# A change to a kernel

A Trainium2 kernel in raw Bass. Each change is traced through the code before it is run; then its result is given, and at the end why.

## The inputs

From the reference program:

~~~python
kernel_name = 'mk_prb_d1_jaxref_r8_8d8976'
~~~

The reference program's inputs, by name, type and shape:

~~~text
L0_attn_x: float32 [16, 256, 128]
L0_attn_Wq: float32 [1024, 128]
L0_attn_Wk: float32 [1024, 128]
L0_attn_Wv: float32 [1024, 128]
L0_attn_Wa: float32 [1024, 128]
L0_attn_ba: float32 [1024]
L0_attn_Wb: float32 [16, 128]
L0_attn_bb: float32 [16]
L0_attn_Wg: float32 [16, 128]
L0_attn_bg: float32 [16]
L0_attn_WaR: float32 [1024, 128]
L0_attn_baR: float32 [1024]
L0_attn_Wo: float32 [128, 1024]
L0_attn_ln_w: float32 [128]
L0_attn_ln_b: float32 [128]
L0_ffn_w1_w: float32 [512, 128]
L0_ffn_w1_s: float32 [512]
L0_ffn_w2_w: float32 [512, 128]
L0_ffn_w2_s: float32 [512]
L0_ffn_h1_w: float32 [512, 512]
L0_ffn_h1_s: float32 [512]
L0_ffn_h2_w: float32 [512, 512]
L0_ffn_h2_s: float32 [512]
L0_ffn_w3_w: float32 [128, 512]
L0_ffn_w3_s: float32 [128]
~~~

## The kernel

This version passes the check below. Parts that the changes do not touch are left out, as marked.

~~~python
import math
from contextlib import ExitStack
import numpy as np
import concourse.bass as bass
from concourse import mybir
F32 = mybir.dt.float32
I32 = mybir.dt.int32
ALU = mybir.AluOpType
ACT = mybir.ActivationFunctionType
AX = mybir.AxisListType
P = 128
B, T, DM = 16, 256, 128
H, DH = 16, 64
DI = H * DH
HID = 512
NBLK = B * T // P
QD = H // 4
NQ = B * QD
LAST = NQ - 1
C = 64
NCH = T // C
SUB = 32
MID = SUB // 2 - 1
BASE = 16
NM = 2 * NCH * 2
RING = 4
EPS = 1e-5
NORM_MIN2 = 1e-24
NORM_SHIFT = 20
EXP_MAX = 180.0
FFN_TOK = 512
GROUPS = B * T // FFN_TOK
LANE_STEPS = 2 * (BASE - 1) + 1
OPS = 6
LANE_W = BASE * SUB
LANE_RUN = LANE_W - BASE
WCOLS = 5 * 256
KF_S, QF_S, KP_S, KF_R, QF_R = range(5)
M_ID, M_BD, M_TRI, M_Z0, M_Z1 = 0, 128, 256, 448, 480
NCONST = 512
SEMAPHORES = {
# ... lines 42 to 60 left out
    "e_rel": "decays from the anchor", "e_k": "decays to the anchor", "e_full": "decays from the chunk's begin, and of the chunk",
    "kdiag": "K^ of the own half", "kfar": "K^ of the first half for the second",
    "kk": "k's operands", "kp": "k's operands of the predictions", "qq": "q's operands", "kf": "k against the state", "ea1": "one over S's gate", "kfull": "operands against the state",
    "kend": "k decayed to the chunk's end", "kT_ps": "turned in PSUM (2)", "kT_sb": "turned in SBUF (2)",
    "pr_ps": "products in PSUM (6 a quad)", "pr_sb": "masked in SBUF (6 a quad)", "n_sb": "N times beta or gamma (2 a quad)",
    "n_out": "N's diagonal blocks in DRAM (8 DMAs a quad)", "n_in": "one block a lane (2 DMAs)",
# ... lines 67 to 89 left out
def delta_rule_layer(nc, x, win, woT, wbg_in, bbg_in, nb_in, lnw, lnb,
                     w1T, w2T, h1T, h2T, w3T, s1, s2, sh1, sh2, s3, consts, out):
    ctx = ExitStack()
    with ctx:
        def sb(name, cols, dt=F32, rows=P):
            return ctx.enter_context(nc.sbuf_tensor(name, [rows, cols], dt))
        bank = [ctx.enter_context(nc.psum_tensor(f"bank{i}", [P, 512], F32)) for i in range(8)]
        s = {name: ctx.enter_context(nc.semaphore(name)) for name in SEMAPHORES}
# ... lines 98 to 107 left out
        def v3(ap, a):
            return ap.rearrange("p (a c) -> p a c", a=a)
        def v4(ap, a, b):
            return ap.rearrange("p (a b c) -> p a b c", a=a, b=b)
        block = ctx.enter_context(nc.Block())
        with ExitStack() as pa:
            def sa(name, cols):
                return pa.enter_context(nc.sbuf_tensor(name, [P, cols], F32))
# ... lines 116 to 132 left out
        with ExitStack() as pb:
            def sbb(name, cols, rows=P):
                return pb.enter_context(nc.sbuf_tensor(name, [rows, cols], F32))
            def ring(name, n, cols):
                return [sbb(f"{name}{i}", cols) for i in range(n)]
# ... lines 138 to 148 left out
            erel = sbb("erel", 4 * T)
            ek = sbb("ek", 4 * T + 2 * T + NM)
            efull = sbb("efull", 4 * (T - C))
            Kt = sbb("Kt", NM * 96)
            kend = sbb("kend", 4 * (T - C))
            kq = sbb("kq", 5 * 2 * T)
            KQF = ring("KQF", RING, 5 * 2 * (T - C))
# ... lines 156 to 158 left out
            AS = ring("AS", 3, NCH * 2 * 3 * C)
            AR = ring("AR", 3, NCH * 2 * 2 * C)
# ... lines 161 to 164 left out
            XF = sbb("XF", NM * C)
# ... lines 166 to 177 left out
        n_dram = nc.dram_tensor("n_dram", (2, 4, NM, SUB, SUB), F32).ap()
        x_dram = nc.dram_tensor("x_dram", (2, 4, NM, SUB, SUB), F32).ap()
        PA0, PA1, PR0, PR1, IV, SB, RB, OB = bank
        hd = [slice(h * DH, (h + 1) * DH) for h in range(2)]
        def kqf(n, kind, p, c):
            o = (kind * 2 + p) * (T - C) + (c - 1) * C
            return KQF[n % RING][:, o:o + C]
        def prod(n, y, c, p, kind):
            o = ((c * 2 + p) * (3 - y) + kind) * C
            return (AS, AR)[y][n % 3][:, o:o + C]
        def zf(n, y, c, p):
            m = y * 2 * NCH + c * 2 + p
            return Zf[n % 2][:, m * C:(m + 1) * C]
        def pc(t, p):
            return t[:, p * DH:(p + 1) * DH]
        def on(n):
            return 0 <= n <= LAST
        def need(eng, name, value):
            if value > 0:
                eng.wait_ge(s[name], value)
        @block.sync
        def _(sp):
# ... lines 200 to 217 left out
            def load_weights(n):
                need(sp, "v_ps", n)
                sp.dma_start(wt[:, :], win[(n // B) * P:(n // B + 1) * P, :]).then_inc(s["w_loaded"], 16)
            def load_wo(n):
                need(sp, "out_ps", n)
                sp.dma_start(v3(wo[:, :], 2), woT[(n // B) * 2 * P:(n // B + 1) * 2 * P, :].rearrange("(p r) m -> r p m", p=2)).then_inc(s["wo_loaded"], 16)
# ... lines 224 to 240 left out
            def blocks_out(n, y):
                need(sp, "n_sb", 2 * n + y + 1)
                if y == 0:
                    need(sp, "n_in", (n - 1) * 2 * 16)
                for e in range(4):
                    quad, cols = slice(e * SUB, (e + 1) * SUB), slice(e % 2 * SUB, (e % 2 + 1) * SUB)
                    src = (AS, AR)[y][n % 3][quad, :].rearrange("p (m k t) -> p m k t", m=2 * NCH, t=C)[:, :, 0, cols]
                    sp.dma_start(n_dram[n % 2, e, y * 2 * NCH:(y + 1) * 2 * NCH].rearrange("m s t -> s m t"), src).then_inc(s["n_out"], 16)
            def lanes_in(n):
                need(sp, "n_out", (n + 1) * 8 * 16)
                need(sp, "lane_step", n * LANE_STEPS)
                half_lanes = 4 * NM
                for j in range(2):
                    run = slice(j * (LANE_W + BASE), j * (LANE_W + BASE) + LANE_RUN)
                    sp.dma_start(lane_n[j * half_lanes:(j + 1) * half_lanes, 0:LANE_RUN],
                                 n_dram[n % 2].rearrange("e m s t -> (e m) (s t)")[:, run]).then_inc(s["n_in"], 16)
            def store(n):
                b = n % B
                need(sp, "acc_add", n + 1)
                sp.dma_start(out[b * T:(b + 1) * T, :].rearrange("(n p) m -> p n m", p=P), v3(acc[:, b * T:(b + 1) * T], 2)).then_inc(s["stored"], 16)
            def body(k):
                if on(k + 1):
                    lanes_out(k + 1)
                if on(k + 2):
                    blocks_out(k + 2, 0)
                    blocks_out(k + 2, 1)
                    lanes_in(k + 2)
                if on(k + 4) and (k + 4) % B == 0:
                    load_weights(k + 4)
                if on(k) and k % B == 0:
                    load_wo(k)
                if on(k - 1) and k - 1 >= (QD - 1) * B:
                    store(k - 1)
# ... lines 274 to 278 left out
        def _(pe):
# ... lines 280 to 329 left out
            def xh(n):
                return xhT[:, (n % B) * T:(n % B + 1) * T]
            def wcol(kind, p):
                return wt[:, kind * 256 + p * P:kind * 256 + (p + 1) * P]
            def project_kq(n):
                need(pe, "w_loaded", (n // B + 1) * 16)
                need(pe, "kT_sb", 2 * (n - 1))
                need(pe, "kn", n)
                need(pe, "vt_sb", n)
                for p in range(2):
                    ins = pe.matmul(PA0[:, p * T:(p + 1) * T], wcol(1, p), xh(n), start=True, stop=True)
                ins.then_inc(s["k_ps"], 1)
                for p in range(2):
                    ins = pe.matmul(PA1[:, p * T:(p + 1) * T], wcol(0, p), xh(n), start=True, stop=True)
                ins.then_inc(s["q_ps"], 1)
            def project_a(n):
                need(pe, "q_sb", n + 1)
                for p in range(2):
                    ins = pe.matmul(PA1[:, p * T:(p + 1) * T], wcol(2, p), xh(n), start=True, stop=True)
                ins.then_inc(s["a_ps"], 1)
            def norms(n):
                need(pe, "k_sq", n + 1)
                need(pe, "er_sb", n + 1)
                pe.matmul(PA1[:, :], cst[:, M_BD:M_BD + P], ksq[:, :], start=True, stop=True).then_inc(s["n2_ps"], 1)
            def project_r(n):
                need(pe, "ea_sb", n + 1)
                for p in range(2):
                    ins = pe.matmul(PA1[:, p * T:(p + 1) * T], wcol(3, p), xh(n), start=True, stop=True)
                ins.then_inc(s["r_ps"], 1)
            def project_v(n):
                need(pe, "n2_cl", n + 1)
                for c in range(NCH):
                    for h in range(2):
                        ins = pe.matmul(PA1[hd[h], c * P:(c + 1) * P], xh(n)[:, c * C:(c + 1) * C], wt[:, 4 * 256 + h * P:4 * 256 + (h + 1) * P],
                                        start=True, stop=True)
                ins.then_inc(s["v_ps"], 1)
            def turn_kend(n):
                need(pe, "kend", n + 1)
                need(pe, "kn", min(n + 2, NQ))
                need(pe, "vt_sb", min(n + 2, NQ))
                for y in range(2):
                    for m in range(6):
                        for h in range(2):
                            ins = pe.matmul((PA0, PA1)[y][hd[h], m * DH:(m + 1) * DH], kend[hd[h], (y * 6 + m) * C:(y * 6 + m + 1) * C],
                                            ident[hd[h], hd[h]], start=True, stop=True)
                    ins.then_inc(s["kT_ps"], 1)
            def products(n, g):
                y, chunks = (0, (g,)) if g < NCH else (1, (2 * (g - NCH), 2 * (g - NCH) + 1))
                kinds, kq_first = (3, 0) if y == 0 else (2, 3)
                dst = (PR0, PR1)[g % 2]
                need(pe, "kp", n + 1)
                need(pe, "qq", n + 1)
                need(pe, "kdiag", n + 1)
                need(pe, "kfar", n + 1)
                need(pe, "pr_sb", OPS * n + g - 1)
                for ci, c in enumerate(chunks):
                    for p in range(2):
                        m = (y * 2 + p) * NCH + c
                        o = (ci * 2 + p) * kinds * C
                        for i in range(2):
                            for h in range(2):
                                rhs = v3(kq[hd[h], :], 5)[:, kq_first:kq_first + kinds, p * T + c * C + i * SUB:p * T + c * C + (i + 1) * SUB]
                                ins = pe.matmul(v3(dst[hd[h], o:o + kinds * C], kinds)[:, :, i * SUB:(i + 1) * SUB],
                                                Kt[hd[h], m * 96 + i * SUB:m * 96 + i * SUB + C], rhs, start=True, stop=True)
                ins.then_inc(s["pr_ps"], 1)
            def level0_nx(n):
# ... lines 396 to 399 left out
                for y in range(2):
                    for c in range(NCH):
                        for p in range(2):
                            m = y * 2 * NCH + c * 2 + p
                            for h in range(2):
                                ins = pe.matmul(IV[hd[h], m * SUB:(m + 1) * SUB], prod(n, y, c, p, 0)[hd[h], :],
                                                v4(XF[hd[h], :], NM, 2)[:, m, :, 0:BASE], start=True, stop=True)
                ins.then_inc(s["nx0"], 1)
            def level0_zd(n):
                need(pe, "p0_sb", n + 1)
                need(pe, "zt", n + 1)
                for m in range(NM):
                    for h in range(2):
                        ins = pe.matmul(IV[hd[h], m * SUB:(m + 1) * SUB], P0[hd[h], m * C:(m + 1) * C],
                                        v4(Zf[n % 2][hd[h], :], NM, 2)[:, m, :, BASE:], start=True, stop=True)
                ins.then_inc(s["zd0"], 1)
            def level1_nx(n):
                need(pe, "xc", n + 1)
                for y in range(2):
                    for c in range(NCH):
                        for p in range(2):
                            m = y * 2 * NCH + c * 2 + p
                            for h in range(2):
                                r, t = slice(h * C, h * C + SUB), slice(h * C + SUB, (h + 1) * C)
                                ins = pe.matmul(IV[t, m * SUB:(m + 1) * SUB], prod(n, y, c, p, 0)[r, SUB:C], Xc[r, m * SUB:(m + 1) * SUB],
                                                start=True, stop=True)
                ins.then_inc(s["nx1"], 1)
            def level1_zd(n):
                need(pe, "p1_sb", n + 1)
                for m in range(NM):
                    for h in range(2):
                        r, t = slice(h * C, h * C + SUB), slice(h * C + SUB, (h + 1) * C)
                        ins = pe.matmul(IV[r, m * SUB:(m + 1) * SUB], P1[t, m * SUB:(m + 1) * SUB], Zf[n % 2][t, m * C + SUB:(m + 1) * C],
                                        start=True, stop=True)
                ins.then_inc(s["zd1"], 1)
            def s_w(n, c):
                need(pe, "ss_sb", 3 * n + c)
                need(pe, "r_sb", 4 * n + c)
                need(pe, "kfull", n + 1)
                for p in range(2):
                    for h in range(2):
                        ins = pe.matmul(pc(SB, p)[hd[h], :], kqf(n, KF_S, p, c)[hd[h], :], pc(Sst[c % 2], p)[hd[h], :], start=True, stop=True)
                ins.then_inc(s["sw_ps"], 1)
# ... lines 443 to 455 left out
            def s_s(n, c):
                need(pe, "sy_sb", 4 * n + c + 1)
                need(pe, "kT_sb", 2 * n + 2)
                for p in range(2):
                    for h in range(2):
                        o = (p * 3 + c) * C
                        ins = pe.matmul(SB[hd[h], 2 * P + p * DH:2 * P + (p + 1) * DH], kendT[n % 3][hd[h], o:o + C], pc(yS[c % 2], p)[hd[h], :],
                                        start=True, stop=True)
                ins.then_inc(s["ss_ps"], 1)
            def s_o(n, c):
                need(pe, "sy_sb", 4 * n + c + 1)
                if c == 0:
                    need(pe, "o_sb", n)
                for p in range(2):
                    for h in range(2):
                        o = OB[hd[h], c * P + p * C:c * P + (p + 1) * C]
                        pe.matmul(o, pc(yS[c % 2], p)[hd[h], :], prod(n, 0, c, p, 1)[hd[h], :], start=(c == 0 and p == 0), stop=False, skip_group_check=True)
                    if c:
                        for h in range(2):
                            o = OB[hd[h], c * P + p * C:c * P + (p + 1) * C]
                            pe.matmul(o, pc(Sst[c % 2], p)[hd[h], :], kqf(n, QF_S, p, c)[hd[h], :], start=False, stop=False, skip_group_check=True)
            def s_p(n, c):
                need(pe, "sy_sb", 4 * n + c + 1)
                need(pe, "ss_sb", 3 * n + min(c + 1, 3))
                for p in range(2):
                    for h in range(2):
                        o = SB[hd[h], 3 * P + p * DH:3 * P + (p + 1) * DH]
                        ins = pe.matmul(o, prod(n, 0, c, p, 2)[hd[h], :], pc(yS[c % 2], p)[hd[h], :], start=True, stop=(c == 0), skip_group_check=True)
                    if c:
                        for h in range(2):
                            o = SB[hd[h], 3 * P + p * DH:3 * P + (p + 1) * DH]
                            ins = pe.matmul(o, kqf(n, KP_S, p, c)[hd[h], :], pc(Sst[c % 2], p)[hd[h], :], start=False, stop=True, skip_group_check=True)
                ins.then_inc(s["sp_ps"], 1)
            def r_w(n, c):
                need(pe, "rs_sb", 3 * n + c)
                need(pe, "ry_sb", 4 * n + c)
                need(pe, "kfull", n + 1)
                for p in range(2):
                    for h in range(2):
                        ins = pe.matmul(pc(RB, p)[hd[h], :], kqf(n, KF_R, p, c)[hd[h], :], pc(Rst[c % 2], p)[hd[h], :], start=True, stop=True)
                ins.then_inc(s["rw_ps"], 1)
            def r_y(n, c):
                if c:
                    need(pe, "rw_sb", 3 * n + c)
                    w = wR[c % 2]
                else:
                    need(pe, "r_sb", 4 * n + 1)
                    need(pe, "ry_sb", 4 * n)
                    w = rS[0]
                for p in range(2):
                    for h in range(2):
                        ins = pe.matmul(RB[hd[h], P + p * DH:P + (p + 1) * DH], zf(n, 1, c, p)[hd[h], :], pc(w, p)[hd[h], :], start=True, stop=True)
                ins.then_inc(s["ry_ps"], 1)
            def r_s(n, c):
                need(pe, "ry_sb", 4 * n + c + 1)
                need(pe, "kT_sb", 2 * n + 2)
                for p in range(2):
                    for h in range(2):
                        o = (6 + p * 3 + c) * C
                        ins = pe.matmul(RB[hd[h], 2 * P + p * DH:2 * P + (p + 1) * DH], kendT[n % 3][hd[h], o:o + C], pc(yR[c % 2], p)[hd[h], :],
                                        start=True, stop=True)
                ins.then_inc(s["rs_ps"], 1)
            def r_o(n, c):
                need(pe, "ry_sb", 4 * n + c + 1)
                for p in range(2):
                    for h in range(2):
                        o = OB[hd[h], c * P + p * C:c * P + (p + 1) * C]
                        ins = pe.matmul(o, pc(yR[c % 2], p)[hd[h], :], prod(n, 1, c, p, 1)[hd[h], :], start=False, stop=(c == 0), skip_group_check=True)
                    if c:
                        for h in range(2):
                            o = OB[hd[h], c * P + p * C:c * P + (p + 1) * C]
                            ins = pe.matmul(o, pc(Rst[c % 2], p)[hd[h], :], kqf(n, QF_R, p, c)[hd[h], :], start=False, stop=True, skip_group_check=True)
                if c == 3:
                    ins.then_inc(s["o_ps"], 1)
            def project_out(n):
                need(pe, "o_sb", n + 1)
                need(pe, "wo_loaded", (n // B + 1) * 16)
                need(pe, "z1", min(n + 2, NQ))
                need(pe, "acc_add", n)
                for b in range(2):
                    for p in range(2):
                        ins = pe.matmul(IV[:, b * DM:(b + 1) * DM], oS[:, p * T + b * P:p * T + (b + 1) * P], wo[:, p * DM:(p + 1) * DM],
                                        start=(p == 0), stop=(p == 1))
                ins.then_inc(s["out_ps"], 1)
# ... lines 540 to 625 left out
        def _(dve):
            chain = [0]
            def link(ins):
                chain[0] += 1
                ins.then_inc(s["dve_link"], 1)
                dve.wait_ge(s["dve_link"], chain[0])
            def n3(t):
                return t[:, :].rearrange("p (n m) -> p n m", n=NBLK)
            def bc(col, n=DM):
                return col.unsqueeze(2).to_broadcast([P, NBLK, n])
            dve.memset(small[:, 0:1], 1.0)
            dve.memset(small[:, 1:2], 0.5 * NORM_SHIFT * math.log(2.0))
# ... lines 638 to 640 left out
            for i, (src, cen, dst) in enumerate(((xa, xc, xc), (xc, sq, sq))):
                link(dve.tensor_reduce(mean, n3(src), axis=AX.X, op=ALU.add))
                link(dve.tensor_scalar(mean, mean, 1.0 / DM, None, ALU.mult))
                dve.tensor_tensor(n3(cen), n3(src), bc(mean), ALU.subtract).then_inc(s["x_ready"], 1)
                dve.wait_ge(s["x_ready"], i + 1)
                dve.wait_ge(s["xc_sq"], i + 1)
                tmp = sq if i == 0 else acc
                link(dve.tensor_reduce(var, n3(tmp), axis=AX.X, op=ALU.add))
                dve.tensor_scalar(var, var, 1.0 / DM, None, ALU.mult).then_inc(s["stat_ready"], 1)
                dve.wait_ge(s["rstd_sq"], i + 1)
                link(dve.reciprocal(rstd, std))
                dve.tensor_tensor(n3(dst), n3(cen), bc(rstd), ALU.mult).then_inc(s["xn_ready"] if i == 0 else s["norm_done"], 1)
                dve.wait_ge(s["xn_ready"] if i == 0 else s["norm_done"], 1)
            dve.tensor_tensor(acc[:, :], xa[:, :], xc[:, :], ALU.add).then_inc(s["acc_init"], 1)
            dve.wait_ge(s["ld_small"], 16 * 6)
            dve.tensor_scalar(nba[:, :], nba[:, :], -1.0, None, ALU.mult).then_inc(s["nba"], 1)
            dve.wait_ge(s["bg_ps"], 2)
            for n in range(2):
                dve.tensor_tensor(v3(bsum[:, n * 512:(n + 1) * 512], 32), v3(bank[n][:, :], 32),
                                  bbg[:, :].unsqueeze(1).to_broadcast([P, 32, 4 * QD]), ALU.add).then_inc(s["bg_add"], 1)
            dve.wait_ge(s["acc_init"], 1)
            dve.wait_ge(s["ld_ffn"], 16 * 10)
            dve.drain().then_inc(s["ffn_added"], 1)
            with dve.Fori(0, GROUPS) as gi:
                for o in range(4):
                    dve.wait_ge(s["silu_sb"], gi * 4 + o + 1)
                    dve.scalar_tensor_tensor(out=hA[:, o * FFN_TOK:(o + 1) * FFN_TOK], in0=bank[2 * (o % 2) + 1][:, :], scalar=sc[:, 4 + o:5 + o],
                                             in1=silu[:, o * FFN_TOK:(o + 1) * FFN_TOK], op0=ALU.mult, op1=ALU.mult).then_inc(s["h1_sb"], 1)
                dve.wait_ge(s["down_ps"], gi + 1)
                dve.tensor_tensor(v3(dn[:, :], 4), v3(bank[4][:, :], 4), s3b[:, :].unsqueeze(1).to_broadcast([P, 4, DM]), ALU.mult).then_inc(s["down_used"], 1)
                dve.wait_ge(s["down_used"], gi + 1)
                av = acc[:, bass.ds(gi * FFN_TOK, FFN_TOK)]
# ... lines 673 to 684 left out
            def clamp_s(n):
                need(dve, "ea_sb", n + 1)
                dve.tensor_scalar(ea[:, 0:2 * T], ea[:, 0:2 * T], EXP_MAX, None, ALU.min).then_inc(s["cl_s"], 1)
            def clamp_r(n):
                need(dve, "er_sb", n + 1)
                dve.tensor_scalar(ea[:, 2 * T:], ea[:, 2 * T:], EXP_MAX, None, ALU.min).then_inc(s["cl_r"], 1)
            def clamp_norms(n):
                need(dve, "n2_ps", n + 1)
                need(dve, "kn", n)
                dve.tensor_scalar(n2[:, :], PA1[:, :], NORM_MIN2, None, ALU.max).then_inc(s["n2_cl"], 1)
            def norm_k(n):
                need(dve, "rn_sb", n + 1)
                need(dve, "kfull", n)
                need(dve, "kfar", n)
                dve.tensor_tensor(kn[:, :], PA0[:, :], n2[:, :], ALU.mult).then_inc(s["kn"], 1)
            def running_sums(n, y):
                need(dve, ("ls_sb", "lr_sb")[y], n + 1)
                if y == 0:
                    need(dve, "e_full", n)
                    need(dve, "dfar", n)
                o = slice(y * 2 * T, (y + 1) * 2 * T)
                dve.tensor_tensor_scan(cum[:, o], rst[:, :], dk[:, o], 0.0, ALU.mult, ALU.add).then_inc(s["cum"], 1)
            def from_anchors(n):
                need(dve, "cum", 2 * n + 2)
                cv = cum[:, :].rearrange("p (g t) -> p g t", t=SUB)
                dve.tensor_tensor(dk[:, 0:4 * T].rearrange("p (g t) -> p g t", t=SUB), cv,
                                  cv[:, :, MID:MID + 1].to_broadcast([P, 2 * NM, SUB]), ALU.subtract).then_inc(s["dm"], 1)
            def both(t):
                return t[:, :].unsqueeze(1).to_broadcast([P, 2, 2 * T])
            def scale_blocks(n, y):
                need(dve, "pr_sb", OPS * n + (NCH, OPS)[y])
                nv = (AS, AR)[y][n % 3][:, :].rearrange("p (c r k t) -> p c r k t", c=NCH, r=2, t=C)[:, :, :, 0, :]
                bv = betas[:, n * NM + y * 8:n * NM + y * 8 + 8].rearrange("p (r c) -> p c r", r=2).unsqueeze(3).to_broadcast([P, NCH, 2, C])
                dve.tensor_tensor(nv, nv, bv, ALU.mult).then_inc(s["n_sb"], 1)
            def own_half(n):
                need(dve, "e_k", n + 1)
                need(dve, "kn", n + 1)
                need(dve, "pr_ps", OPS * n)
                need(dve, "kend", n)
                for y in range(2):
                    ins = dve.tensor_tensor(v4(Kt[:, y * 8 * 96:(y + 1) * 8 * 96], 8, 3)[:, :, 0:3:2, :], v4(ek[:, y * 2 * T:(y + 1) * 2 * T], 8, 2), v4(kn[:, :], 8, 2), ALU.mult)
                ins.then_inc(s["kdiag"], 1)
            def operands_k(n):
                need(dve, "e_rel", n + 1)
                need(dve, "kn", n + 1)
                need(dve, "pr_ps", OPS * n)
                dve.tensor_tensor(v3(kq[:, :], 5)[:, 0:4:3, :], v3(erel[:, :], 2), both(kn), ALU.mult).then_inc(s["kk"], 1)
            def operands_q(n):
                need(dve, "e_rel", n + 1)
                need(dve, "q_sb", n + 1)
                need(dve, "pr_ps", OPS * n)
                dve.tensor_tensor(v3(kq[:, :], 5)[:, 1:5:3, :], v3(erel[:, :], 2), both(q), ALU.mult).then_inc(s["qq"], 1)
            def operands_prev(n):
                need(dve, "kk", n + 1)
                kv = v3(kq[:, :], 5)
                dve.scalar_tensor_tensor(out=kv[:, 2], in0=ea[:, 0:2 * T], scalar=1.0, in1=kv[:, 0], op0=ALU.add, op1=ALU.mult).then_inc(s["kp"], 1)
            def mask_products(n, g):
                need(dve, "pr_ps", OPS * n + g + 1)
                src = (PR0, PR1)[g % 2]
                if g < NCH:
                    dst, kinds, reps = AS[n % 3][:, g * 6 * C:(g + 1) * 6 * C], 3, 2
                else:
                    dst, kinds, reps = AR[n % 3][:, (g - NCH) * 8 * C:(g - NCH + 1) * 8 * C], 2, 4
                mask = cst[:, M_TRI:M_TRI + kinds * C].bitcast(I32).unsqueeze(1).to_broadcast([P, reps, kinds * C])
                dve.copy_predicated(v3(dst, reps), mask, v3(src[:, 0:reps * kinds * C], reps)).then_inc(s["pr_sb"], 1)
            def turn_inverse(n):
                need(dve, "x_in", (n + 1) * 4 * 16)
                need(dve, "ry_ps", 4 * (n - 1))
                dve.transpose(Zf[n % 2][:, :], XF[:, :]).then_inc(s["zt"], 1)
            def level0(n):
                need(dve, "zd0", n + 1)
                need(dve, "zt", n + 1)
                mask = v3(cst[:, M_Z0:M_Z0 + SUB].bitcast(I32), 2).unsqueeze(1).to_broadcast([P, NM, 2, BASE])
                src = v4(IV[:, :], NM, 2)
                zv = Zf[n % 2][:, :].rearrange("p (m i e t) -> p m i e t", m=NM, i=2, e=2)[:, :, :, 1, :]
                dve.copy_predicated(zv, mask, src).then_inc(s["z0"], 1)
            def turn_level0(n):
                need(dve, "z0", n + 1)
                need(dve, "nx1", n)
                dve.transpose(v3(Xc[:, :], NM), v3(Zf[n % 2][:, :], NM)[:, :, 0:SUB]).then_inc(s["xc"], 1)
            def level1(n):
                need(dve, "zd1", n + 1)
                mask = cst[:, M_Z1:M_Z1 + SUB].bitcast(I32).unsqueeze(1).to_broadcast([P, NM, SUB])
                dve.copy_predicated(v3(Zf[n % 2][:, :], NM)[:, :, SUB:], mask, v3(IV[:, :], NM)).then_inc(s["z1"], 1)
            def s_right(n, c):
                need(dve, "sw_ps", 3 * n + c)
                dve.tensor_tensor(wS[c % 2][:, :], vt[n % RING][:, c * P:(c + 1) * P], SB[:, 0:P], ALU.subtract).then_inc(s["sw_sb"], 1)
            def s_state(n, c):
                need(dve, "ss_ps", 3 * n + c + 1)
                if c == 0:
                    dve.tensor_copy(Sst[1][:, :], SB[:, 2 * P:3 * P]).then_inc(s["ss_sb"], 1)
                else:
                    need(dve, "ss_sb", 3 * n + c)
                    need(dve, "e_full", n + 1)
                    for p in range(2):
                        ins = dve.scalar_tensor_tensor(out=pc(Sst[(c + 1) % 2], p), in0=pc(Sst[c % 2], p), scalar=dec[n % RING][:, p * NCH + c:p * NCH + c + 1],
                                                       in1=SB[:, 2 * P + p * DH:2 * P + (p + 1) * DH], op0=ALU.mult, op1=ALU.add)
                    ins.then_inc(s["ss_sb"], 1)
            def s_clip(n, c):
                need(dve, "sp_ps", 4 * n + c + 1)
                left = SB[:, 3 * P:4 * P]
                dve.tensor_tensor(left, vt[n % RING][:, c * P:(c + 1) * P], left, ALU.subtract).then_inc(s["sr_sub"], 1)
                need(dve, "sr_sub", 4 * n + c + 1)
                dve.tensor_scalar(rS[c % 2][:, :], left, 1.0, -1.0, ALU.min, ALU.max).then_inc(s["r_sb"], 1)
            def r_right(n, c):
                need(dve, "rw_ps", 3 * n + c)
                need(dve, "r_sb", 4 * n + c + 1)
                dve.tensor_tensor(wR[c % 2][:, :], rS[c % 2][:, :], RB[:, 0:P], ALU.subtract).then_inc(s["rw_sb"], 1)
            def r_state(n, c):
                need(dve, "rs_ps", 3 * n + c + 1)
                if c == 0:
                    dve.tensor_copy(Rst[1][:, :], RB[:, 2 * P:3 * P]).then_inc(s["rs_sb"], 1)
                else:
                    need(dve, "rs_sb", 3 * n + c)
                    need(dve, "e_full", n + 1)
                    for p in range(2):
                        o = (2 + p) * NCH + c
                        ins = dve.scalar_tensor_tensor(out=pc(Rst[(c + 1) % 2], p), in0=pc(Rst[c % 2], p), scalar=dec[n % RING][:, o:o + 1],
                                                       in1=RB[:, 2 * P + p * DH:2 * P + (p + 1) * DH], op0=ALU.mult, op1=ALU.add)
                    ins.then_inc(s["rs_sb"], 1)
            def s_solved(n, c):
                need(dve, "sy_ps", 4 * n + c + 1)
                bv = betas[:, n * NM + 0 + c:n * NM + 0 + c + 5:4]
                dve.tensor_tensor(v3(yS[c % 2][:, :], 2), v3(SB[:, P:2 * P], 2), bv.unsqueeze(2).to_broadcast([P, 2, DH]), ALU.mult).then_inc(s["sy_sb"], 1)
            def r_solved(n, c):
                need(dve, "ry_ps", 4 * n + c + 1)
                bv = betas[:, n * NM + 8 + c:n * NM + 8 + c + 5:4]
                dve.tensor_tensor(v3(yR[c % 2][:, :], 2), v3(RB[:, P:2 * P], 2), bv.unsqueeze(2).to_broadcast([P, 2, DH]), ALU.mult).then_inc(s["ry_sb"], 1)
            def add_out(n):
                need(dve, "out_ps", n + 1)
                need(dve, "acc_add", n)
                t = acc[:, (n % B) * T:(n % B + 1) * T]
                dve.tensor_tensor(t, t, IV[:, 0:T], ALU.add).then_inc(s["acc_add"], 1)
            def body(k):
                a, b, l, d, e = on(k + 3), on(k + 2), on(k + 1), on(k), on(k - 1)
                if d:
                    s_solved(k, 0)
                if b:
                    mask_products(k + 2, 0)
                if d:
                    s_state(k, 0)
                if a:
                    clamp_s(k + 3)
                if b:
                    mask_products(k + 2, 1)
                if d:
                    s_clip(k, 0)
                if a:
                    clamp_r(k + 3)
                if b:
                    mask_products(k + 2, 2)
                if d:
                    s_right(k, 1)
                    r_solved(k, 0)
                if b:
                    mask_products(k + 2, 3)
                    scale_blocks(k + 2, 0)
                if d:
                    s_solved(k, 1)
                if a:
                    running_sums(k + 3, 0)
                    clamp_norms(k + 3)
                if d:
                    r_state(k, 0)
                if a:
                    running_sums(k + 3, 1)
                if b:
                    mask_products(k + 2, 4)
                if d:
                    s_state(k, 1)
                if b:
                    mask_products(k + 2, 5)
                    scale_blocks(k + 2, 1)
                if a:
                    from_anchors(k + 3)
                if d:
                    s_clip(k, 1)
                    r_right(k, 1)
                if a:
                    norm_k(k + 3)
                if e:
                    add_out(k - 1)
                if d:
                    s_right(k, 2)
                    r_solved(k, 1)
                if l:
                    turn_inverse(k + 1)
                if d:
                    s_solved(k, 2)
                    r_state(k, 1)
                    s_state(k, 2)
                if a:
                    own_half(k + 3)
                if d:
                    s_clip(k, 2)
                    r_right(k, 2)
                if a:
                    operands_k(k + 3)
                if l:
                    level0(k + 1)
                    turn_level0(k + 1)
                if d:
                    s_right(k, 3)
                    r_solved(k, 2)
                if a:
                    operands_q(k + 3)
                if d:
                    s_solved(k, 3)
                    r_state(k, 2)
                if a:
                    operands_prev(k + 3)
                if d:
                    s_clip(k, 3)
                    r_right(k, 3)
                if l:
                    level1(k + 1)
                if d:
                    r_solved(k, 3)
            for k in range(-3, LAST + 2):
                body(k)
        @block.gpsimd
        def _(pool):
            def far(n):
                need(pool, "cum", 2 * n + 2)
                need(pool, "e_k", n)
                cm = v3(cum[:, :], NM)
                anchor = cm[:, :, SUB + MID:SUB + MID + 1]
                pool.tensor_tensor(v3(dk[:, 4 * T:6 * T], NM), cm[:, :, 0:SUB], anchor.to_broadcast([P, NM, SUB]), ALU.subtract)
                pool.tensor_tensor(v3(dk[:, 6 * T:], NM), anchor, cm[:, :, C - 1:C], ALU.subtract).then_inc(s["dfar"], 1)
            def against_state(n):
                r = n % RING
                need(pool, "e_full", n + 1)
                need(pool, "kn", n + 1)
                need(pool, "q_sb", n + 1)
                need(pool, "o_ps", n - RING + 1)
                kv = v4(KQF[r][:, :], 5, 2)
                ef = v4(efull[:, :], 2, 2)
                def late(t):
                    return v3(t[:, :], 2)[:, :, C:].unsqueeze(1).to_broadcast([P, 2, 2, T - C])
                pool.tensor_tensor(kv[:, KF_S:KF_R + 1:3], ef, late(kn), ALU.mult).then_inc(s["kf"], 1)
                pool.tensor_tensor(kv[:, QF_S:QF_R + 1:3], ef, late(q), ALU.mult)
                need(pool, "kf", n + 1)
                need(pool, "ea1", n + 1)
                pool.tensor_tensor(kv[:, KP_S], v3(ea1[:, :], 2), kv[:, KF_S], ALU.mult).then_inc(s["kfull"], 1)
            def far_half(n):
                need(pool, "e_k", n + 1)
                need(pool, "kn", n + 1)
                need(pool, "pr_ps", OPS * n)
                need(pool, "kend", n)
                pool.tensor_tensor(v4(Kt[:, :], 2, 8)[:, :, :, SUB:2 * SUB], v4(ek[:, 4 * T:6 * T], 2, 8),
                                   v3(kn[:, :], 8)[:, :, 0:SUB].unsqueeze(1).to_broadcast([P, 2, 8, SUB]), ALU.mult).then_inc(s["kfar"], 1)
            def to_end(n):
                need(pool, "kdiag", n + 1)
                need(pool, "kfar", n + 1)
                need(pool, "kT_ps", 2 * n)
                pool.tensor_tensor(v4(kend[:, :], 4, 3), v4(Kt[:, :], 4, NCH)[:, :, 0:3, SUB:],
                                   v3(ek[:, 6 * T:], 4)[:, :, 0:3].unsqueeze(3).to_broadcast([P, 4, 3, C]), ALU.mult).then_inc(s["kend"], 1)
            def small_inverses(n):
                L = P
                done = n * LANE_STEPS
                need(pool, "x_out", n * 2 * 16)
                pool.tensor_copy(v3(lane_x[:, :], BASE)[:, :, 0:BASE], v3(lane_id[:, :], BASE)).then_inc(s["lane_step"], 1)
                need(pool, "n_in", (n + 1) * 2 * 16)
                xv = v3(lane_x[:, :], BASE)[:, :, 0:BASE]
                for m in range(BASE - 1):
                    rows = BASE - 1 - m
                    tv = lane_t[:, 0:rows * (m + 1)].rearrange("p (t j) -> p t j", t=rows)
                    need(pool, "lane_step", done + 2 * m + 1)
                    pool.tensor_tensor(tv, lane_n[:, m * SUB + m + 1:m * SUB + BASE].unsqueeze(2).to_broadcast([L, rows, m + 1]),
                                       xv[:, m, 0:m + 1].unsqueeze(1).to_broadcast([L, rows, m + 1]), ALU.mult).then_inc(s["lane_step"], 1)
                    need(pool, "lane_step", done + 2 * m + 2)
                    pool.tensor_tensor(xv[:, m + 1:, 0:m + 1], xv[:, m + 1:, 0:m + 1], tv, ALU.subtract).then_inc(s["lane_step"], 1)
            def body(k):
                if on(k + 1):
                    small_inverses(k + 1)
                if on(k + 3):
                    far(k + 3)
                    against_state(k + 3)
                    far_half(k + 3)
                    to_end(k + 3)
            pool.wait_ge(s["ffn_added"], GROUPS + 1)
            pool.wait_ge(s["bg_ready"], 1)
            for t in [lane_id, lane_x, XF]:
                pool.memset(t[:, :], 0.0)
            pool.drain().then_inc(s["zeroed"], 1)
            pool.wait_ge(s["zeroed"], 2)
            pool.memset(lane_id[:, 0:BASE * BASE:BASE + 1], 1.0)
            pool.drain().then_inc(s["ready"], 1)
            pool.wait_ge(s["ready"], 2)
            for k in range(-3, LAST + 2):
                body(k)
        @block.scalar
        def _(act):
            def stats(i, src, dst):
                act.wait_ge(s["x_ready"], i + 1)
                act.activation(dst[:, :], src[:, :], ACT.Square).then_inc(s["xc_sq"], 1)
                act.wait_ge(s["stat_ready"], i + 1)
                act.activation(st[:, 2 * NBLK:3 * NBLK], st[:, NBLK:2 * NBLK], ACT.Sqrt, bias=small[:, 2:3]).then_inc(s["rstd_sq"], 1)
            stats(0, xc, sq)
            stats(1, sq, acc)
            act.wait_ge(s["ld_small"], 16 * 6)
            for norm in range(2):
                for gr in range(8):
                    act.wait_ge(s["xnT_ps"], 8 * norm + gr + 1)
                    if norm == 0:
                        act.activation(xnT[:, gr * 512:(gr + 1) * 512], bank[gr][:, :], ACT.Copy).then_inc(s["xnT_sb"], 1)
                    else:
                        act.activation(xhT[:, gr * 512:(gr + 1) * 512], bank[gr][:, :], ACT.Identity, scale=lnp[:, 0:1], bias=lnp[:, 1:2]).then_inc(s["xnT_sb"], 1)
            for n in range(2):
                act.wait_ge(s["bg_add"], n + 1)
                src = bsum[:, n * 512:(n + 1) * 512].rearrange("p (b c g r) -> p g b c r", b=B // 2, c=NCH, g=QD)
                dst = betas[:, :].rearrange("p (g b r c) -> p g b c r", g=QD, b=B, r=4)
                for g in range(QD):
                    ins = act.activation(dst[:, g, n * (B // 2):(n + 1) * (B // 2)], src[:, g], ACT.Sigmoid)
            ins.then_inc(s["bg_ready"], 1)
            act.wait_ge(s["bg_ready"], 1)
            act.wait_ge(s["ld_ffn"], 16 * 10)
            with act.Fori(0, GROUPS) as gi:
                for o in range(4):
                    act.wait_ge(s["up_ps"], gi * 4 + o + 1)
                    act.activation(silu[:, o * FFN_TOK:(o + 1) * FFN_TOK], bank[2 * (o % 2)][:, :], ACT.Silu, scale=sc[:, o:o + 1]).then_inc(s["silu_sb"], 1)
                for o in range(4):
                    act.wait_ge(s["g1_ps"], gi * 4 + o + 1)
                    act.activation(hB[:, o * FFN_TOK:(o + 1) * FFN_TOK], bank[4 + o % 2][:, :], ACT.Gelu, scale=sc[:, 8 + o:9 + o]).then_inc(s["g1_sb"], 1)
                for o in range(4):
                    act.wait_ge(s["g2_ps"], gi * 4 + o + 1)
                    act.activation(hA[:, o * FFN_TOK:(o + 1) * FFN_TOK], bank[6 + o % 2][:, :], ACT.Gelu, scale=sc[:, 12 + o:13 + o]).then_inc(s["g2_sb"], 1)
            act.wait_ge(s["ready"], 2)
            act.wait_ge(s["nba"], 1)
            def squares(n):
                need(act, "k_ps", n + 1)
                for name in ("kfull", "kfar", "kdiag", "kk"):
                    need(act, name, n)
                act.activation(ksq[:, :], PA0[:, :], ACT.Square).then_inc(s["k_sq"], 1)
            def copy_q(n):
                need(act, "q_ps", n + 1)
                need(act, "qq", n)
                need(act, "kfull", n)
                act.activation(q[:, :], PA1[:, :], ACT.Copy).then_inc(s["q_sb"], 1)
            def gate(n, y):
                need(act, ("a_ps", "r_ps")[y], n + 1)
                if y == 0:
                    need(act, "kp", n)
                    need(act, "kfull", n)
                for p in range(2):
                    col = (n // B) * 4 + y * 2 + p
                    ins = act.activation(ea[:, (y * 2 + p) * T:(y * 2 + p + 1) * T], PA1[:, p * T:(p + 1) * T], ACT.Exp, scale=-1.0, bias=nba[:, col:col + 1])
                ins.then_inc(s[("ea_sb", "er_sb")[y]], 1)
            def gate_inverse(n):
                need(act, "cl_s", n + 1)
                need(act, "kfull", n)
                act.activation(v3(ea1[:, :], 2), v3(ea[:, 0:2 * T], 2)[:, :, C:], ACT.Identity, bias=small[:, 0:1]).then_inc(s["ea1"], 1)
            def log_decay(n, y):
                need(act, ("cl_s", "cl_r")[y], n + 1)
                need(act, "zd0", n - 2)
                o = slice(y * 2 * T, (y + 1) * 2 * T)
                act.activation(dk[:, o], ea[:, o], ACT.Ln, bias=small[:, 0:1]).then_inc(s[("ls_sb", "lr_sb")[y]], 1)
            def norms(n):
                need(act, "n2_cl", n + 1)
                act.activation(n2[:, :], n2[:, :], ACT.Ln, scale=float(2 ** NORM_SHIFT)).then_inc(s["rn_ln"], 1)
                need(act, "rn_ln", n + 1)
                act.activation(n2[:, :], n2[:, :], ACT.Exp, scale=-0.5, bias=small[:, 1:2]).then_inc(s["rn_sb"], 1)
            def copy_v(n):
                need(act, "v_ps", n + 1)
                need(act, "sr_sub", 4 * (n - RING + 1))
                act.activation(vt[n % RING][:, :], PA1[:, :], ACT.Copy).then_inc(s["vt_sb"], 1)
            def from_begin(n):
                need(act, "cum", 2 * n + 2)
                need(act, "kfull", n)
                need(act, "ss_sb", 3 * (n - RING + 1))
                need(act, "rs_sb", 3 * (n - RING + 1))
                act.activation(dec[n % RING][:, :], v3(cum[:, :], NM)[:, :, C - 1], ACT.Exp, scale=-1.0)
                act.activation(v3(efull[:, :], 4), v3(cum[:, :], 4)[:, :, C:], ACT.Exp, scale=-1.0).then_inc(s["e_full"], 1)
            def from_anchor(n):
                need(act, "dm", n + 1)
                need(act, "kp", n)
                need(act, "qq", n)
                act.activation(erel[:, :], dk[:, 0:4 * T], ACT.Exp, scale=-1.0).then_inc(s["e_rel"], 1)
            def to_anchor(n):
                need(act, "dm", n + 1)
                need(act, "dfar", n + 1)
                need(act, "kdiag", n)
                need(act, "kend", n)
                act.activation(ek[:, :], dk[:, :], ACT.Exp).then_inc(s["e_k"], 1)
            def copy_kend(n):
                need(act, "rs_ps", 3 * (n - 2))
                for y in range(2):
                    need(act, "kT_ps", 2 * n + y + 1)
                    act.activation(kendT[n % 3][:, y * 2 * (T - C):(y + 1) * 2 * (T - C)], (PA0, PA1)[y][:, 0:2 * (T - C)], ACT.Copy).then_inc(s["kT_sb"], 1)
            def level0(n):
                need(act, "nx0", n + 1)
                need(act, "e_k", min(n + 3, NQ))
                need(act, "e_rel", min(n + 3, NQ))
                act.activation(v4(P0[:, 0:NM * C], NM, 2)[:, :, :, 0:BASE], v4(IV[:, :], NM, 2), ACT.Copy, scale=-1.0).then_inc(s["p0_sb"], 1)
            def level1(n):
                need(act, "nx1", n + 1)
                act.activation(P1[:, :], IV[:, :], ACT.Copy, scale=-1.0).then_inc(s["p1_sb"], 1)
            def copy_out(n):
                need(act, "o_ps", n + 1)
                need(act, "out_ps", n)
                act.activation(oS[:, :].rearrange("p (r c t) -> p c r t", r=2, c=NCH), v4(OB[:, :], NCH, 2), ACT.Copy).then_inc(s["o_sb"], 1)
            def body(k):
                a, b, l, d, e = on(k + 3), on(k + 2), on(k + 1), on(k), on(k - 1)
                if a:
                    squares(k + 3)
                if e:
                    copy_out(k - 1)
                if a:
                    copy_q(k + 3)
                if a:
                    gate(k + 3, 0)
                    gate(k + 3, 1)
                if a:
                    gate_inverse(k + 3)
                    log_decay(k + 3, 0)
                    log_decay(k + 3, 1)
                if a:
                    norms(k + 3)
                    from_begin(k + 3)
                if a:
                    from_anchor(k + 3)
                if a:
                    to_anchor(k + 3)
                    copy_v(k + 3)
                if l:
                    level0(k + 1)
                if b:
                    copy_kend(k + 2)
                if l:
                    level1(k + 1)
            for k in range(-3, LAST + 2):
                body(k)
def kernel(**inputs):
    import concourse.bacc as _bacc
    from concourse import mybir as _mybir
    from concourse.bass_utils import run_bass_kernel_spmd as _run
    a = {k.removeprefix("L0_"): np.asarray(w) for k, w in inputs.items()}
    arrays = {
        "x": a["attn_x"].reshape(B * T, DM),
        "win": np.concatenate(
            [a[f"attn_{w}"].reshape(QD, 4 * DH, DM).transpose(0, 2, 1) for w in ("Wq", "Wk", "Wa", "WaR")]
            + [a["attn_Wv"].reshape(QD, 2, 2, DH, DM).transpose(0, 4, 2, 1, 3).reshape(QD, DM, 4 * DH)], axis=2).reshape(QD * DM, WCOLS),
        "woT": a["attn_Wo"].T,
        "wbg": np.stack([a["attn_Wb"], a["attn_Wg"]]).reshape(2, QD, 2, 2, DM).transpose(4, 3, 1, 0, 2).reshape(DM, 2 * H),
        "bbg": np.stack([a["attn_bb"], a["attn_bg"]]).reshape(2, QD, 2, 2).transpose(3, 1, 0, 2).reshape(2, 4 * QD),
        "nb": np.stack([a["attn_ba"].reshape(QD, 2, P), a["attn_baR"].reshape(QD, 2, P)], axis=1).transpose(3, 0, 1, 2).reshape(P, 4 * QD),
        "lnw": a["attn_ln_w"].reshape(DM, 1), "lnb": a["attn_ln_b"].reshape(DM, 1),
        "w1T": a["ffn_w1_w"].T, "w2T": a["ffn_w2_w"].T, "h1T": a["ffn_h1_w"].T, "h2T": a["ffn_h2_w"].T,
        "w3T": a["ffn_w3_w"].T,
        **{n: a[k].reshape(HID // P, P).T for n, k in (("s1", "ffn_w1_s"), ("s2", "ffn_w2_s"), ("sh1", "ffn_h1_s"), ("sh2", "ffn_h2_s"))},
        "s3": a["ffn_w3_s"],
        "consts": constant_tiles().reshape(P, NCONST),
    }
    nc = _bacc.Bacc("TRN2", target_bir_lowering=False, num_devices=1)
    feed, args = {}, []
    for name, w in arrays.items():
        w = np.ascontiguousarray(w)
        feed[f"in_{name}"] = w
        args.append(nc.dram_tensor(f"in_{name}", w.shape, _mybir.dt.from_np(w.dtype), kind="ExternalInput").ap())
    out = nc.dram_tensor("out_y", (B * T, DM), F32, kind="ExternalOutput").ap()
    delta_rule_layer(nc, *args, out)
    r = _run(nc, [feed], core_ids=[0])
    return r.results[0]["out_y"].reshape(B, T, DM)
~~~

## The check

Each version is built for the chip and then run in the instruction-level simulator with its race detector on. The run must end, and the outputs must be finite and agree with the reference within bounds. A version can fail by a data race, a semaphore race, a deadlock, NaN or inf, wrong values, a read of memory that it has not written, or a refusal by the build. The simulator fills memory that was never written with NaN and refuses most reads of bytes that still belong to an earlier tile.

## Change 1, to the kernel above

~~~diff
--- before.py
+++ after.py
@@ -933,12 +933,6 @@
                 need(pool, "kend", n)
                 pool.tensor_tensor(v4(Kt[:, :], 2, 8)[:, :, :, SUB:2 * SUB], v4(ek[:, 4 * T:6 * T], 2, 8),
                                    v3(kn[:, :], 8)[:, :, 0:SUB].unsqueeze(1).to_broadcast([P, 2, 8, SUB]), ALU.mult).then_inc(s["kfar"], 1)
-            def to_end(n):
-                need(pool, "kdiag", n + 1)
-                need(pool, "kfar", n + 1)
-                need(pool, "kT_ps", 2 * n)
-                pool.tensor_tensor(v4(kend[:, :], 4, 3), v4(Kt[:, :], 4, NCH)[:, :, 0:3, SUB:],
-                                   v3(ek[:, 6 * T:], 4)[:, :, 0:3].unsqueeze(3).to_broadcast([P, 4, 3, C]), ALU.mult).then_inc(s["kend"], 1)
             def small_inverses(n):
                 L = P
                 done = n * LANE_STEPS
@@ -961,7 +955,6 @@
                     far(k + 3)
                     against_state(k + 3)
                     far_half(k + 3)
-                    to_end(k + 3)
             pool.wait_ge(s["ffn_added"], GROUPS + 1)
             pool.wait_ge(s["bg_ready"], 1)
             for t in [lane_id, lane_x, XF]:
@@ -1066,6 +1059,16 @@
                 need(act, "kdiag", n)
                 need(act, "kend", n)
                 act.activation(ek[:, :], dk[:, :], ACT.Exp).then_inc(s["e_k"], 1)
+            def to_end(n):
+                need(act, "kdiag", n + 1)
+                need(act, "kfar", n + 1)
+                need(act, "kT_ps", 2 * n)
+                for m in range(4):
+                    for c in range(3):
+                        o = (m * NCH + c) * 96 + SUB
+                        ins = act.activation(kend[:, (m * 3 + c) * C:(m * 3 + c + 1) * C], Kt[:, o:o + C], ACT.Copy,
+                                             scale=ek[:, 6 * T + m * NCH + c:6 * T + m * NCH + c + 1])
+                ins.then_inc(s["kend"], 1)
             def copy_kend(n):
                 need(act, "rs_ps", 3 * (n - 2))
                 for y in range(2):
@@ -1106,6 +1109,8 @@
                 if a:
                     to_anchor(k + 3)
                     copy_v(k + 3)
+                if b:
+                    to_end(k + 2)
                 if l:
                     level0(k + 1)
                 if b:
~~~

### Trace

1. The diff, in order.
 - Hunk 1 removes `to_end` from the Pool block. It read `Kt` and `ek[:, 6*T:]`, wrote `kend`, waited on `kdiag`, `kfar` and `kT_ps`, and raised `kend` by 1.
 - Hunk 2 removes the call `to_end(k + 3)` at the end of Pool's `body`.
 - Hunk 3 adds `to_end` to the scalar block with the same three waits. It issues twelve `ACT.Copy` activations of [128, 64] with a [128, 1] `scale` from `ek`, and the last raises `kend`.
 - Hunk 4 calls `to_end(k + 2)` under `if b:` in ScalarE's `body`, after `to_anchor(k + 3)` and `copy_v(k + 3)` and before `level0(k + 1)`.

2. Indices of the new function. The old view `v4(Kt, 4, NCH)` has groups of 4 chunks, each 96 wide, columns from `SUB`. The new `o = (m * NCH + c) * 96 + SUB` gives 32 for m=0, c=0; 128 for m=0, c=1; and (12+2)*96+32 = 1376 for m=3, c=2, ending at 1440 of 1536. The output goes from 0 to (3*3+2+1)*64 = 768 = 4*(T-C). The scale column is 6*256 + m*4 + c, from 1536 to 1550, inside the width 1024+512+16 = 1552. These match the old `ek` view, so the products would be the same.

3. Operand legality. Input, output and scale are all fp32 SBUF on 128 partitions. The Trainium skill's ScalarE page allows scale as an immediate or a [128,1] per-partition operand, and the passing code already gives Gelu and Silu an SBUF scale column. The tables page says Copy has its own operand handling in the back end but states no ban on a pointer scale. No refusal is shown by the code.

4. Who waits on `kend`? The printed waiters are `turn_kend(n)` on TensorE with n+1, `own_half(n)` on VectorE with n, `far_half(n)` on Pool with n, and `to_anchor(n)` on ScalarE with n. The last one is now on the same engine that produces `kend`, so program order inside ScalarE decides.

5. First trip, k = -3. Here a = on(0) is true and b = on(-1) is false.
 - ScalarE runs `squares(0)` through `to_anchor(0)` and `copy_v(0)`.
 - `to_anchor(0)` has `need(act, "kend", 0)`, and `need` emits nothing when the value is 0.
 - `to_end` is not called because b is false. `level0`, `copy_kend` and `level1` are also skipped.
 - So after this body `kend` is 0. Pool has no producer left, and no other printed line increments `kend`.

6. Can the other engines progress for quad 0?
 - VectorE: `own_half(0)` waits `e_k` 1, `kn` 1, and `kend` 0, which is empty. It raises `kdiag` to 1.
 - Pool: `far_half(0)` waits `e_k` 1 and `kn` 1 and raises `kfar` to 1. `against_state(0)` raises `kfull` to 1.
 So the inputs of `to_end(0)` become available, and only the place of its instructions on ScalarE remains in question.

7. Second trip, k = -2. Here a = on(1) and b = on(0) are both true. The ScalarE order is `squares(1)`, `copy_q(1)`, both gates, `gate_inverse(1)`, both `log_decay(1)`, `norms(1)`, `from_begin(1)`, `from_anchor(1)`, `to_anchor(1)`, `copy_v(1)`, and only then `to_end(0)`.
 Question: does `to_anchor(1)` need what `to_end(0)` gives? Its lines, unchanged in the diff context, are:
 - `need(act, "kdiag", n)`
 - `need(act, "kend", n)`
 With n = 1 this is `wait_ge(kend, 1)`. The first increment of `kend` is on the last activation of `to_end(0)`, which stands later in the same body. The Trainium skill's page on TensorE states that ScalarE's queue is strict FIFO, and a wait ahead in the program holds what comes behind it. The wait for 1 therefore sits in front of the only instruction that could satisfy it.

8. Could any earlier call supply the increment? `on(k + 2)` is first true at k = -2, so `to_end(0)` has no earlier trip. In general at trip k, `to_anchor(k+3)` needs `kend` k+3, while calls before it in program order have covered quads 0 to k+1, a count of k+2. The shortfall is one on every trip. A middle trip, k = 10, asks for 13 with 12 available. At the tail, k = LAST - 2, a is false and the wait vanishes, but that trip is never reached.

9. What the rest does.
 - TensorE: `turn_kend(0)` waits `kend` 1 and stays blocked wherever its hidden call stands. Its `kT_ps` feeds `copy_kend(0)`, which is also behind the stuck wait.
 - VectorE: `own_half(1)` waits `e_k` 2 and `kend` 1, and neither arrives.
 - Pool: `far_half(1)` stops likewise. Nothing frees ScalarE.

10. Is a fault met earlier than the hang? Before `to_anchor(1)` ScalarE has issued no new instruction, and the removed Pool instruction leaves only fewer accesses. Accesses that used `kend` as an ordering are `Kt` rewrites by `own_half(1)` and `far_half(1)`, both still held by `kend` 1. `dk` is written by `far(1)` after `e_k` 1, which `to_end` never ordered. The `ksq`, `q` and `ea` rewrites of quad 1 wait on `kfull`, `kfar`, `kdiag`, `kk`, `qq` and `kp`, none of which came from `to_end`. `norm_k(1)` overwrites `kn` after `kfull` 1 and `kfar` 1; the removed function did not read `kn`. No data race, semaphore race or unwritten read opens in this prefix.

11. Left-out lines (TensorE's `body`, `level0_nx`, `s_y`, `lanes_out`, `constant_tiles`) do not touch ScalarE's program order, so the finding does not depend on them.

12. Weighing. The offsets and operands are sound, and the new product would be right if it ran. The one-quad delay was not carried into the position: ScalarE waits for `kend` 1 in `to_anchor(1)` before its own `to_end(0)`. This is certain on every schedule and precedes every new access, so the forecast is a run that stops with all engines waiting. The small remaining doubt is a build refusal of the `Copy` with a tensor scale.

Verdict before the run: it deadlocks (chance of passing: 2 in 100).

### Result

The version deadlocked.

~~~text
DeadlockException: Deadlock detected!
simulate(): machine quiescent with 7 timeline(s) still parked — deadlock:
  Core 0: ACT waits for an instruction of its own.
  The program has branches, so an instruction said to be still to come may never run.
  Core 0: ACT is stuck at I-49051 (Activation, kernel.py:1061): kend (Sem166) is 0 and must be >= 1. ACT I-49067 (Activation, kernel.py:1069) would add 1, but comes 14 instructions after this wait, on the same engine; 63 more instructions would add to it.
  Core 0: SP is stuck at I-87 (EventSemaphore, just before kernel.py:232): lane_step (Sem174) is 0 and must be >= 31. PL I-43737 (TensorCopy, kernel.py:940) would add 1, but comes 3 instructions after I-43734, where PL is stuck; 1983 more instructions would add to it.
  Core 0: PE is stuck at I-2229 (EventSemaphore, just before kernel.py:373): kend (Sem166) is 0 and must be >= 1. ACT I-49067 (Activation, kernel.py:1069) would add 1, but comes 14 instructions after I-49051, where ACT is stuck; 63 more instructions would add to it.
  Core 0: PL is stuck at I-43734 (EventSemaphore, just before kernel.py:934): e_k (Sem156) is 1 and must be >= 2. ACT I-49051 (Activation, kernel.py:1061) would add 1, but ACT is stuck at it; 62 more instructions would add to it.
  Core 0: DVE is stuck at I-35066 (EventSemaphore, just before kernel.py:725): e_k (Sem156) is 1 and must be >= 2. ACT I-49051 (Activation, kernel.py:1061) would add 1, but ACT is stuck at it; 62 more instructions would add to it.
~~~

## Trying a fix

Steps 7 and 8 found this fault. ACT's I-49051 is `to_anchor(1)`, waiting for `kend` 1, and I-49067, the last activation of `to_end(0)`, comes 14 instructions later on ACT. The repair must put `to_end(k + 2)` ahead of `to_anchor(k + 3)`, which also rewrites `ek`.

~~~diff
--- before.py
+++ after.py
@@ -1107,9 +1107,9 @@
                 if a:
                     from_anchor(k + 3)
+                if b:
+                    to_end(k + 2)
                 if a:
                     to_anchor(k + 3)
                     copy_v(k + 3)
-                if b:
-                    to_end(k + 2)
                 if l:
                     level0(k + 1)
~~~

At trip k, `to_end(k + 2)` now supplies the `kend` count k+3 that `to_anchor(k + 3)` awaits, and reads `ek` before it is rewritten. Its own waits, `kdiag` and `kfar` at k+3 and `kT_ps` at 2(k+2), should be met by the previous trip's work; `copy_kend(k + 1)` already awaited that `kT_ps`. The remaining risk is TensorE's left-out order and the `Copy` with a column scale, which was built but never executed. Both look small. Chance of passing: 90 in 100.

The patched version passed the check.

The run confirms the new order and, executed for the first time, the twelve `Copy` activations with a column scale; the patched version was not run on a chip. The patch cures the fault: `to_end(k + 2)` now precedes the wait that counts it. `copy_v(k + 3)` comes behind it, but already stood behind `to_anchor(k + 3)`, which needs `kend` anyway. The product stays on ScalarE, one trip late.

## Why change 1 failed

The deciding rule is in the code: an engine cannot pass a wait that only its own later instruction meets. The Trainium skill calls ScalarE's queue strict FIFO, so a chip would hang too (not run).

The wait itself is sound: it keeps `ek` from being overwritten before the decay to the chunk's end has read it. In the first kernel Pool ran `to_end(k + 3)` in its own program order, with nothing of `to_anchor(1)` ahead of `to_end(0)`, so quad 0's increment could arrive in time.

The trace in hindsight. The forecast was right, and step 7 decided it. Step 8 overstates with "The shortfall is one on every trip": at k = -3 the demand is 0 with 0 calls before it. Its middle trip is right, 13 asked and 12 available. Step 9's stalls of VectorE, Pool and TensorE match the message. Step 10's list of accesses that `kend` orders is incomplete: the rewrite of `ek` by `to_anchor(1)` and the read of `kend` by `turn_kend(0)` belong to it, and both are held by `kend` 1 too. The doubt in step 12 about a refusal of `Copy` with a tensor scale is settled: the program was built, and the patched version with the same activations passed. Step 11 rightly kept the finding off the left-out lines.

To carry over. When a producer moves to another engine, list every wait on its semaphore on that engine. For every trip, the first ones included, check that each wait's count can be reached without an increment that stands behind the wait in that engine's program order, above all when the call is also delayed by one iteration.
